# A change to a kernel

A Trainium2 kernel in Tile. Each change is traced through the code before it is run; then its result is given, and at the end why.

## The inputs

From the reference program:

~~~python
kernel_name = 'mk_macaron_d1_jaxref_r8_fdc018'
_drawn_inputs = setup_inputs
def setup_inputs(seed: int=0):
    np.random.seed(seed)
    _w = jnp.asarray
    def _L0_attn_setup():
        import jax, jax.numpy as jnp
        import numpy as np
        D_MODEL = 256
        N_HEADS = 16
        HEAD_DIM = D_MODEL // N_HEADS
        key = jax.random.key(seed)
        ks = jax.random.split(key, 5)
        b, l, d = (2, 256, D_MODEL)
        x = jax.random.normal(ks[0], (b, l, d), dtype=jnp.float32)
        s_qkv = 1.0 / np.sqrt(d)
        W_qkv = jax.random.uniform(ks[1], (3 * d, d), dtype=jnp.float32, minval=-s_qkv, maxval=s_qkv)
        b_qkv = jax.random.uniform(ks[2], (3 * d,), dtype=jnp.float32, minval=-s_qkv, maxval=s_qkv)
        W_out = jax.random.uniform(ks[3], (d, d), dtype=jnp.float32, minval=-s_qkv, maxval=s_qkv)
        b_out = jax.random.uniform(ks[4], (d,), dtype=jnp.float32, minval=-s_qkv, maxval=s_qkv)
        return {'x': x, 'W_qkv': W_qkv, 'b_qkv': b_qkv, 'W_out': W_out, 'b_out': b_out}
    _L0_attn_in = _L0_attn_setup()
    def _L0_ffn_setup():
        import jax, jax.numpy as jnp
        import numpy as np
        HIDDEN = 256
        N_EXPERTS = 8
        N_SHARED = 2
        TOP_K = 2
        MOE_FF = 176
        SHARED_FF = N_SHARED * MOE_FF
        SCALE = 2.5
        BATCH, SEQ = (2, 128)
        key = jax.random.key(seed)
        ks = jax.random.split(key, 8)
        s = 0.02
        return {'hidden_states': jax.random.normal(ks[0], (BATCH, SEQ, HIDDEN), jnp.float32), 'gate_w': jax.random.normal(ks[1], (N_EXPERTS, HIDDEN), jnp.float32) * s, 'shared_wg': jax.random.normal(ks[2], (SHARED_FF, HIDDEN), jnp.float32) * s, 'shared_wu': jax.random.normal(ks[3], (SHARED_FF, HIDDEN), jnp.float32) * s, 'shared_wd': jax.random.normal(ks[4], (HIDDEN, SHARED_FF), jnp.float32) * s, 'exp_wg': jax.random.normal(ks[5], (N_EXPERTS, MOE_FF, HIDDEN), jnp.float32) * s, 'exp_wu': jax.random.normal(ks[6], (N_EXPERTS, MOE_FF, HIDDEN), jnp.float32) * s, 'exp_wd': jax.random.normal(ks[7], (N_EXPERTS, HIDDEN, MOE_FF), jnp.float32) * s}
    _L0_ffn_in = _L0_ffn_setup()
    _d = {'L0_attn_x': _L0_attn_in['x'], 'L0_attn_W_qkv': _L0_attn_in['W_qkv'], 'L0_attn_b_qkv': _L0_attn_in['b_qkv'], 'L0_attn_W_out': _L0_attn_in['W_out'], 'L0_attn_b_out': _L0_attn_in['b_out'], 'L0_ffn_gate_w': _L0_ffn_in['gate_w'], 'L0_ffn_shared_wg': _L0_ffn_in['shared_wg'], 'L0_ffn_shared_wu': _L0_ffn_in['shared_wu'], 'L0_ffn_shared_wd': _L0_ffn_in['shared_wd'], 'L0_ffn_exp_wg': _L0_ffn_in['exp_wg'], 'L0_ffn_exp_wu': _L0_ffn_in['exp_wu'], 'L0_ffn_exp_wd': _L0_ffn_in['exp_wd']}
    _x0 = _d['L0_attn_x']
    _d['L0_attn_x'] = jax.random.normal(jax.random.fold_in(jax.random.key(seed), 1), (4, 1024, 256), dtype=_x0.dtype)
    del _x0
    return _d
def setup_inputs(seed=0):
    import zlib
    import numpy as np
    out = dict(_drawn_inputs(seed))
    spreads = {}
    factors = {'L0_ffn_shared_wg': 2.873,
     'L0_ffn_shared_wu': 2.839,
     'L0_ffn_shared_wd': 2.84,
     'L0_ffn_gate_w': 3.099,
     'L0_ffn_exp_wg': 2.689}
    for name, (base, spread) in spreads.items():
        noise = np.random.default_rng([zlib.crc32(name.encode()), seed]).standard_normal(out[name].shape)
        drawn = base * np.exp(spread * noise) if base else spread * noise
        out[name] = jnp.asarray(drawn.astype(out[name].dtype))
    for name, factor in factors.items():
        out[name] = (out[name] * factor).astype(out[name].dtype)
    return out
~~~

## The kernel

This version passes the check below. Parts that the changes do not touch are left out, as marked.

~~~python
import bisect
from functools import partial
import numpy as np
import concourse.bass as bass
import concourse.tile as tile
from concourse import mybir
from concourse.masks import make_identity
from concourse._compat import with_exitstack
F32 = mybir.dt.float32
F32R = mybir.dt.float32r
BF16 = mybir.dt.bfloat16
F16 = mybir.dt.float16
# ... lines 13 to 19 left out
B, L, D = 4, 1024, 256
T = B * L
NT = T // 128
NX = 8
FF = 176
WBLK = 2432
# ... lines 26 to 28 left out
GROUPS2 = ((0, 16), (16, 16))
# ... lines 30 to 39 left out
POOL_E = "gpsimd"
TURN = 5.0
PUT = 5.8
WEXP = 10.0
# ... lines 44 to 49 left out
AGAIN = 1
# ... lines 51 to 55 left out
AHEAD = 2
# ... lines 57 to 60 left out
LOW = NX * WBLK * 4
ROUTED = 22656
FIXED = True
def bc(ap, shape):
    return ap.to_broadcast(shape)
class Q:
    __slots__ = ("t", "needs", "tags", "eng", "after", "bufs", "mem", "act", "rush")
    def __init__(self, t, needs=(), tags=(), eng="tensor", after=(), bufs=(), mem=(), act=None, rush=0.0):
        self.t, self.needs, self.tags, self.eng, self.after, self.bufs, self.mem = t, needs, tags, eng, after, bufs, mem
        self.act, self.rush = act, rush
class Arena:
# ... lines 72 to 88 left out
    def plan(self, wants):
        blocks, got = list(self.blocks), []
        for key, n, side in wants:
# ... lines 92 to 97 left out
            bisect.insort(blocks, (at, at + n, key))
            got.append((at, at + n, key))
        return blocks, got
class Plan:
    SYNC = 0.07
    def __init__(self):
        self.clock = dict.fromkeys(("tensor", "vector", "scalar", "gpsimd", "sync"), 0.0)
        self.boxes, self.slots, self.done, self.stale, self.home, self.last = {}, [], set(), set(), {}, {}
        self.slot_of = {}
        self.table = None
        self.arena = Arena(ARENA, LOW)
    def box(self, ap):
        name = ap.tensor.name
        home = self.home.get(name)
        dims = ap.ap
        if not isinstance(ap.offset, int):
            return home[0] if home else "wexp", 0, 128, 0, 1 << 40
        step = dims[0][0] if dims[0][0] else 1
        p0, f0 = divmod(ap.offset, step) if dims[0][1] > 1 or step > 1 else (0, ap.offset)
# ... lines 117 to 119 left out
        if home:
            name, f0, f1 = home[0], f0 + home[1], f1 + home[1]
# ... lines 122 to 130 left out
    def touch(self, ap, write, t, eng):
# ... lines 132 to 136 left out
        key = (p0, p1, f0, f1, eng, write)
        bs[key] = max(t, bs.get(key, 0.0))
# ... lines 139 to 142 left out
    def take(self, want, rings):
        self.arena.blocks, ((s, e, _),) = self.arena.plan([want])
        t = max([p[2] for p in self.arena.past if p[0] < e and s < p[1]], default=0.0)
        for r in rings:
            r.base, s = s, s + r.size
            self.boxes[r.key] = {(0, 128, r.base, s, None, True): t}
            self.last[r.key] = t
    def take_part(self, want, ring):
        self.arena.blocks, ((s, e, _),) = self.arena.plan([want])
        t = max([p[2] for p in self.arena.past if p[0] < e and s < p[1]], default=0.0)
        self.boxes.setdefault(ring.key, {})[0, 128, s, e, None, True] = t
        self.last[ring.key] = max(t, self.last.get(ring.key, 0.0))
    def free(self, key, rings):
        i = next(i for i, b in enumerate(self.arena.blocks) if b[2] == key)
        s, e, _ = self.arena.blocks.pop(i)
        self.arena.past.append((s, e, max(self.last[r.key] for r in rings)))
# ... lines 159 to 176 left out
    def start(self, q):
        if any(f not in self.done for f in q.after):
            return None
        if q.mem and self.arena.plan(q.mem) is None:
# ... lines 181 to 184 left out
        for ring in q.bufs:
            if ring.base is not None:
                f0, f1 = ring.span()
                for k, b in self.boxes[ring.key].items():
                    if k[2] < f1 and f0 < k[3]:
                        t = max(t, b + self.SYNC)
        for tag in q.tags:
            free = self.open_slots(tag)
            if not free:
                return None
            t = max(t, min(s[0] for s in free) + self.SYNC)
            if tag != "d":
                room = PSUM_MAX[tag] - sum(s[2] == tag for s in self.slots)
                busy = sorted((s[0] for s in free if s[4] == tag), reverse=True)
# ... lines 199 to 201 left out
    def run(self, streams):
        live = [(g, next(g, None)) for g in streams]
        live = [x for x in live if x[1] is not None]
        while live:
# ... lines 206 to 212 left out
            assert ready, [(g.__name__, q.t, q.after, q.mem) for g, q in live]
# ... lines 214 to 221 left out
class Ordered:
    def __init__(self, tc, plan, name, pin):
        self.tc, self.plan, self.name, self.pin = tc, plan, name, pin
        self.engine, self.last = getattr(tc.nc, name), []
    def cost(self, op, outs, ins, extra):
        def free(a):
# ... lines 228 to 231 left out
        n = max(free(a) for a in outs[:1] + (ins[:1] if self.name != "tensor" else []))
        if self.name == "tensor":
# ... lines 234 to 236 left out
            if dt == F32:
                m = outs[0].ap[0][1]
                first = m > 32 or outs[0].offset // outs[0].ap[0][0] == 0
                return (4 * n / 2400.0 if first else 0.025), 0.126
            if not isinstance(ins[1].offset, int):
# ... lines 242 to 256 left out
    def __getattr__(self, op):
        f = getattr(self.engine, op)
        def call(*a, **k):
            r = f(*a, **k)
            if op == "value_load":
                self.plan.issue(self.name, 0.05, (), a[:1])
            if isinstance(r, bass.BassInstruction):
# ... lines 264 to 266 left out
                if "out" not in k:
                    outs, aps = aps[:1] + outs, aps[1:]
                ins = aps + ins
                off = k.get("in_offset")
                put = k.get("out_offset")
                for o in (off, put):
                    if o is not None:
                        ins.append(o.ap)
                cost, tail = self.cost(op, outs, ins, "bias" in k)
                if op == "activation" and a[2] in (AF.Silu, AF.Exp, AF.Sigmoid) and a[2] != self.plan.table:
                    self.plan.table = a[2]
                    self.plan.clock[self.name] += 1.283
                self.plan.issue(self.name, cost, outs, ins, tail, "dma" in op, put is not None)
                if self.pin:
                    for name in self.last[:1] if put is not None else self.last:
                        self.tc.add_manual_dep(
                            r.ins, name,
                            mybir.DependencyInfo(mybir.DependencyClass.NoSync, mybir.DependencyReason.DATA),
                            reason="order",
                        )
                    self.last = self.last + [r.ins.name] if put is not None else [r.ins.name]
            return r
        return call
class Engines:
    def __init__(self, tc, plan):
        for n in ("tensor", "vector", "scalar", "gpsimd", "sync"):
            setattr(self, n, Ordered(tc, plan, n, n in PIN))
class Ring:
    def __init__(self, net, key, shape, dt, bufs, side="hi"):
        self.net, self.key, self.shape, self.dt, self.bufs, self.side = net, key, shape, dt, bufs, side
        self.words = int(np.prod(shape[1:]))
        self.each = (self.words * mybir.dt.size(dt) + 31) // 32 * 32
        self.base, self.count, self.live, self.made = None, 0, [], {}
    @property
    def size(self):
        return self.each * self.bufs
    def view(self, i):
        i %= self.bufs
        if i not in self.made:
            at = self.base + i * self.each
            t = self.net.hand.alloc_sbuf_tensor_at(f"{self.key}_{i}", list(self.shape), self.dt, offset=self.net.arena + at)
# ... lines 308 to 313 stand in the diff
    def get(self):
        assert self.base is not None, self.key
        i, self.count = self.count, self.count + 1
        if FIXED:
            return self.view(i)
        t = self.net.trial.tile(self.shape, self.dt, name=f"{self.key}_{i}")
        self.net.plan.home[t.tensor.name] = (self.key, self.base + (i % self.bufs) * self.each)
        self.live.append(t.tensor.name)
        if len(self.live) > self.bufs:
            self.net.plan.stale.add(self.live.pop(0))
        return t
    def free(self):
        self.net.plan.stale.update(self.live)
        self.base = None
class Net:
    def __init__(self, ctx, tc, ins, out):
        self.tc = tc
        self.plan = Plan()
        self.nc = Engines(tc, self.plan)
        self.ins, self.out = ins, out
        self.const = ctx.enter_context(tc.tile_pool(name="const", bufs=1))
        self.ps = ctx.enter_context(tc.tile_pool(name="ps", bufs=1, space=PSUM))
        self.dram = ctx.enter_context(tc.tile_pool(name="scratch", bufs=1, space=DRAM))
        self.banks = {}
        for i in range(SHARED + 1):
            p = self.ps.tile([128, 512], F32, name=f"bank{i}")
            slot = [0.0, p, None, i == SHARED, None]
            self.plan.slots.append(slot)
            self.plan.slot_of[p.tensor.name] = slot
        if FIXED:
            self.hand, self.arena = tc.nc, (tc.nc.sbuf_usable_end - ARENA) // 32 * 32
        else:
            self.trial = ctx.enter_context(tc.tile_pool(name="trial", bufs=1))
        self.constants()
    def psum(self, tag):
        slot = min(self.plan.open_slots(tag), key=lambda s: s[0])
        slot[2] = slot[4] = tag
        return slot[1]
    def drop(self, *ps):
        for p in ps:
            self.plan.slot_of[p.tensor.name][2] = None
    def constants(self):
# ... lines 356 to 361 left out
        nc.gpsimd.affine_select(
            out=self.lower, in_=self.ones, pattern=[[1, 128]], compare_op=ALU.is_gt,
            fill=0.0, base=0, channel_multiplier=-1,
# ... lines 365 to 367 left out
        nc.gpsimd.affine_select(
            out=self.cmask[:, 384:512], in_=self.cmask[:, 384:512], pattern=[[-1, 128]],
            compare_op=ALU.is_ge, fill=-1e30, base=0, channel_multiplier=1,
        )
        it = cp.tile([128, 128], I32, name="it")
        nc.gpsimd.iota(it, pattern=[[1, 128]], base=0, channel_multiplier=0)
# ... lines 374 to 378 left out
        nc.gpsimd.iota(ii, pattern=[[128, 2 * NT]], base=0, channel_multiplier=1)
# ... lines 380 to 383 left out
        self.before = cp.tile([128, NX, NX], F32, name="before")
        nc.vector.memset(self.before, 128.0)
        nc.gpsimd.affine_select(
            out=self.before, in_=self.before, pattern=[[1, NX], [-1, NX]], compare_op=ALU.is_gt,
            fill=0.0, base=0, channel_multiplier=0,
# ... lines 389 to 393 left out
class Phase:
    SETS = {}
    def __init__(self, net, key):
        self.net, self.key, self.nc, self.plan, self.ins = net, key, net.nc, net.plan, net.ins
# ... lines 398 to 400 left out
        for group in self.SETS.values():
            for name, spec in group.items():
                self.rings[name] = Ring(net, f"{key}.{name}", *spec)
    def f(self, *a):
        return (self.key,) + a
    def flag(self, *a):
        self.plan.done.add(self.f(*a))
# ... lines 408 to 411 left out
    def g_memory(self, group, t, after=()):
        rings = [self.rings[n] for n in self.SETS[group]]
        want = self.key + group, sum(r.size for r in rings), rings[0].side
        yield Q(t, eng="sync", after=after, mem=(want,))
        self.plan.take(want, rings)
        self.flag("mem", group)
    def free(self, group):
        rings = [self.rings[n] for n in self.SETS[group]]
        self.plan.free(self.key + group, rings)
        for r in rings:
            r.free()
        self.flag("free", group)
    def split(self, hi, lo, src, eng="vector"):
        self.nc.scalar.copy(hi, src)
        getattr(self.nc, eng).tensor_tensor(lo, src, hi.bitcast(F32), ALU.subtract)
# ... lines 427 to 433 left out
    def g_weight(self, t, key, pair, raw, width, count, flag, after=(), scale=None):
        nc = self.nc
        for i in range(count):
            yield Q(t + 0.5 * i, eng="sync", after=after, bufs=self.rg(raw))
            if i == 0:
                hi, lo = (self.sb(p) for p in pair)
            r = self.sb(raw)
            c = slice(i * width, (i + 1) * width)
            nc.sync.dma_start(r[:, 0:width], self.ins[key][:, c])
# ... lines 443 to 445 left out
            self.split(hi[:, c], lo[:, c], r[:, 0:width])
        self.w[flag] = (hi, lo)
        self.flag("w", flag)
    def turned(self, n, xns, w, gate):
        nc = self.nc
        hi = lo = None
        for k in range(2):
# ... lines 453 to 457 left out
            if k == 0:
                hi, lo = self.sb("xth"), self.sb("xtl")
            nc.scalar.copy(hi[:, k, :], p)
            nc.vector.tensor_tensor(lo[:, k, :], p, hi[:, k, :].bitcast(F32), ALU.subtract)
            self.drop(p)
        self.xt[n] = (hi, lo)
# ... lines 464 to 509 left out
def feed_sets(groups, sides, many, again, ahead):
# ... lines 511 to 513 left out
    return last | {
        "dense": dict(
# ... lines 516 to 522 left out
        "wexp": dict(wexp=([128, NX * WBLK], F32R, 1, "lo")),
        "wraw": dict(raw=([128, 608], F32, 2, sides[3])),
# ... lines 525 to 536 left out
            xg=([128, 256], F32, XG, sides[0]), gh=([128, 256], F32R, 3, sides[0]), gl=([128, 256], F32R, 3, sides[0]), rs_=([128, FF], F32, 2, sides[0]),
            hb=([128, 192], F32, 3, sides[0]), ah=([128, 128], F32R, BACK, sides[0]), al=([128, 128], F32R, BACK, sides[0]), rr=([128, 128], F32R, BACK, sides[0]),
            yo=([128, 256], F32, 3, sides[0]),
        ),
        "comb": dict(
            slot=([128, nj], I32, 2, sides[1]), goal=([128, nj], I32, 2, sides[1]), texp=([1, nj], I32, 2, sides[1]),
            wt0=([128, nt], F32, 2, sides[1]), wt1=([128, nt], F32, 2, sides[1]),
            cx=([128, many, 256], F32, ahead, sides[1]), cy=([128, many, 512], F32, 2 if again else 3, sides[1]),
        ),
    }
class FeedForward(Phase):
    def __init__(self, net, key, src, dst, base, ready, mem, late, groups, sides, many, again=0, ahead=3):
        self.SETS, self.groups, self.again, self.ahead = feed_sets(groups, sides, many, again, ahead), groups, again, ahead
        super().__init__(net, key)
        self.src, self.dst, self.base, self.many = src, dst, base, many
        self.xt, self.gu, self.hs, self.rt, self.r, self.seq, self.w, self.late = {}, {}, {}, {}, {}, [], {}, {}
        self.mid = net.dram.tile([T, D], F32, name=f"{key}mid")
        for gi, (t0, nt) in enumerate(groups):
            nj = 2 * nt + NX - 1
            self.rt[gi] = dict(
                gi=gi, t0=t0, nt=nt, nj=nj,
                xnd=net.dram.tile([nt * 128, D], F32, name=f"{key}xnd{gi}"),
                ysd=net.dram.tile([(2 * nt + nj) * 128, D], F32, name=f"{key}ysd{gi}"), puts=[],
            )
        self.chunks = list(range(0, NT, 4))
        start = self.early(len(self.chunks))
        F = self.f
        def when(n):
            after = (F("mem", "dx"),) + ready(4 * n + 3) if n < len(self.chunks) else (F("fetch", len(self.seq) - 1 - HOLDOFF[n - len(self.chunks)]),)
            return self.chunk_at(n) - EARLY, after, ((F("gu", n - 2, 2),) if n > 1 else ())
        def store(t):
            r = next(r for r in self.rt.values() if r["t0"] <= t < r["t0"] + r["nt"])
            return r["xnd"][(t - r["t0"]) * 128:(t - r["t0"] + 1) * 128, :]
        dense = (F("mem", "dense"),)
        self.streams = [
            self.g_memory("dense", base - 20, mem),
            self.g_memory("dx", base - 20, mem + dense),
            self.g_memory("dwr", base - 20, mem + ((F("mem", "dx"),) if sides[2] != "hi" else (F("mem", "route"),))),
            self.g_weights(base),
            self.g_memory("wraw", base - 18, mem + (F("mem", "dwr"),)),
            self.g_memory("routed", base - 18, mem + ((F("mem", "route"), F("free", "wraw"), F("free", "dwr")) if sides[2] != "hi" else ())),
            self.g_memory("comb", base - 19, mem + dense + ((F("w", "sd"),) if sides[2] != "hi" else ())),
            self.g_memory("route", base - 19, mem + (F("mem", "comb"),)),
            self.g_norm(src, self.chunks, when, store, again),
            self.g_gateup(), self.g_glu(), self.g_down(), self.g_experts(base + WEXP, 4.0, mem + dense),
            self.g_fetch(), self.g_routed(), self.g_turn(), self.g_act(), self.g_back(), self.g_out(),
        ]
        if again:
            self.streams.append(self.g_memory("fin", base, mem + (F("free", "wexp"),)))
        for gi, (t0, nt) in enumerate(groups):
            r = self.rt[gi]
            r["at"] = self.early((t0 + nt) // 4)
            r["start"] = max(start, r["at"] + 10)
            start = r["start"] + TILE * r["nj"]
            r["end"] = start
            self.seq += [(r, j) for j in range(r["nj"])]
            self.streams += [self.g_route(gi), self.g_combine(gi)]
    def early(self, n):
        whole = len(self.chunks) - self.again
        return self.base + CHUNK * min(n, whole) + 3.0 * max(0, n - whole)
    def chunk_at(self, n):
        if n < len(self.chunks):
            return self.early(n)
        return self.rt[len(self.groups) - 1]["end"] - LATE + CHUNK * (n - len(self.chunks))
    def passes(self):
        n = len(self.chunks)
        for i, t0 in enumerate(self.chunks):
            yield i, t0, int(i >= n - self.again)
        for i in range(n, n + self.again):
            yield i, self.chunks[i - self.again], 2
    def g_weights(self, base):
        dense = (self.f("mem", "dwr"),)
        yield from self.g_weight(base - 14.1, "sgu", ("sgh", "sgl"), "wr", 768, 2, "sg", dense)
        yield from self.g_weight(base - 4, "sdn", ("sdh", "sdl"), "wr", 768, 1, "sd", dense)
        self.free("dwr")
    def g_experts(self, t0, dt, after):
        nc = self.nc
        ring, each = self.rings["wexp"], WBLK * 4
        ring.base, self.wf = 0, None
        parts = [(e, a) for e in range(NX) for a in (0, 608)]
        held = []
        for n, (e, a) in enumerate(parts + [(NX, 0)]):
            if n < len(parts):
                if a == 0:
                    want = f"{ring.key}{e}", each, e * each
                    yield Q(t0 + dt * n - 4, eng="sync", after=after, mem=(want,))
                    self.plan.take_part(want, ring)
                    if e == NX - 1:
                        self.flag("mem", "wexp")
# ... lines 626 to 639 stand in the diff
        for n, t0, part in self.passes():
            if part == 1:
                yield Q(self.chunk_at(n), tags=("a",), after=(self.f("n", n), self.f("w", "sg")))
                hi, lo = self.xt[n]
                p = self.psum("a")
                ops = []
                for k in range(2):
                    c = slice(k * 768 + 352, k * 768 + 360)
                    wh, wl = (w[:, c] for w in self.w["sg"])
                    ops += [(wh, hi[:, k, :]), (wh, lo[:, k, :]), (wl, hi[:, k, :])]
                self.mm3(p[0:8, :], ops)
                self.gu[n, 2, 0] = p
                self.flag("gu", n, 2)
                continue
            for m in range(3):
                for s in range(2):
                    after = (self.f("n", n), self.f("w", "sg")) + ((self.f("y", len(self.seq) - 1 - KEEP),) if part == 2 else ())
                    yield Q(self.chunk_at(n) + 2.6 * m + 1.3 * s, tags=("a",), after=after)
                    hi, lo = self.xt[n]
                    p = self.psum("a")
                    ops = []
                    for k in range(2):
                        c = slice(k * 768 + (3 * s + m) * 128, k * 768 + (3 * s + m + 1) * 128)
                        wh, wl = (w[:, c] for w in self.w["sg"])
                        ops += [(wh, hi[:, k, :]), (wh, lo[:, k, :]), (wl, hi[:, k, :])]
                    self.mm3(p, ops)
                    self.gu[n, m, s] = p
                self.flag("gu", n, m)
    def g_glu(self):
        nc = self.nc
        for n, t0, part in self.passes():
            for m in (2,) if part == 1 else range(3):
                at = self.chunk_at(n) + 2.6 * m + 2.6 if part != 1 else self.chunk_at(n) + 1.5
                scores = m == 2 and part != 2
                yield Q(at, eng="scalar", after=(self.f("gu", n, m),), act=AF.Silu if part != 1 else None,
                        bufs=self.rg(*((["s"] if part != 1 else []) + (["lg"] if scores else []))))
                g = self.gu.pop((n, m, 0))
                if scores:
                    lg = self.sb("lg")
                    nc.scalar.copy(lg, g[0:8, :] if part == 1 else g[96:104, :])
                if part == 1:
                    self.drop(g)
                else:
                    u = self.gu.pop((n, m, 1))
                    s = self.sb("s")
                    nc.scalar.activation(s, g, AF.Silu)
                    self.drop(g)
                    yield Q(at + 0.5, needs=(s, u), eng="vector")
                    nc.vector.tensor_tensor(s, s, u, ALU.mult)
                    self.drop(u)
                    full = n - 1 if part == 0 else n - 1 - self.again * (n == len(self.chunks))
                    yield Q(at + 1.0, needs=(s,), eng="scalar", after=(self.f("down", full),) if n and (m or self.rings["hh"].bufs < 4) else (), bufs=self.rg("hh", "hl"))
                    a, b = self.sb("hh"), self.sb("hl")
                    nc.scalar.copy(a, s)
                    (nc.gpsimd if m in POOL_H else nc.vector).tensor_tensor(b, s, a.bitcast(F32), ALU.subtract)
                    self.hs[n, m] = (a, b)
                    self.flag("h", n, m)
                if scores:
                    yield from self.scores(t0, lg, at)
# ... lines 699 to 714 left out
    def g_down(self):
        nc = self.nc
        ahead, many = [], self.many
        todo = [(n, t0, i) for n, t0, part in self.passes() if part != 1 for i in range(4)]
        late = len(self.chunks)
        def load(n, t0, i):
            t = t0 + i
            yield Q(self.chunk_at(n) + 8.5 + i, eng="sync", after=(self.f("n", n),), bufs=self.rg("xr") if n < late or t % many == 0 else ())
            if n < late or t % many == 0:
                self.xr = self.sb("xr")
            x = self.xr[:, 0 if n < late else t % many, :]
# ... lines 726 to 728 left out
        for k, (n, t0, i) in enumerate(todo):
# ... lines 730 to 746 left out
            ring, x = ahead.pop(0)
# ... lines 748 to 750 left out
            if n < late:
                yield Q(at + 1.4, needs=(x,), eng="sync")
                nc.sync.dma_start(self.mid[(t0 + i) * 128:(t0 + i + 1) * 128, :], x)
            elif (t0 + i) % many == many - 1:
                self.late[t0 + i + 1 - many] = ring
                self.flag("late", t0 + i + 1 - many)
            if more and i == 3:
                yield from load(*todo[k + 1])
        yield Q(at, eng="sync", after=(self.f("scores", len(self.groups) - 1),) + ((self.f("x", "done", len(self.groups) - 1),) if self.again else ()))
        self.free("dense")
        self.free("dx")
    def g_route(self, gi):
        nc, net = self.nc, self.net
        R = partial(Q, rush=NEAR)
        r = self.rt[gi]
        nt, nj, at = r["nt"], r["nj"], r["at"] - RUSH
# ... lines 767 to 773 left out
        yield R(at, eng="scalar", after=(self.f("logits", gi), self.f("mem", "route")) + ((self.f("routed", gi - 1),) if gi else ()))
# ... lines 775 to 797 left out
        yield R(at, needs=(oh,), eng=V)
        nc.vector.memset(both[:, nt, :], 0.0)
        nc.vector.tensor_tensor(both[:, 0:nt, :], oh[:, 0], oh[:, 1], ALU.add)
        yield R(at, needs=(both,), tags=("m",))
# ... lines 802 to 809 left out
        yield R(at, needs=(pc,), eng=V)
        nc.vector.tensor_tensor(cmp_, bc(pc[:, n8:n8 + NX, None], S4), bc(net.steps[:, None, 0:nt + 1], S4), ALU.is_gt)
        yield R(at, needs=(cmp_,), eng=V)
        nc.vector.tensor_reduce(tiles, cmp_, AX.X, ALU.add)
        prod, start, ends = sm("prod", NX, NX), sm("start", NX), sm("ends", NX)
        yield R(at, needs=(tiles,), eng=V)
        nc.vector.tensor_tensor(prod, net.before, bc(tiles[:, None, :], [128, NX, NX]), ALU.mult)
        yield R(at, needs=(prod,), eng=V)
        nc.vector.tensor_reduce(start, prod, AX.X, ALU.add)
        pos = sc
        yield R(at, needs=(start,), eng=V)
# ... lines 821 to 825 left out
        yield R(at, needs=(sc,), eng=V)
        nc.vector.tensor_tensor(t2, bc(pos[:, None, :, :], [128, 2, nt, NX]), oh, ALU.mult)
        yield R(at, needs=(tmp,), eng=V)
        nc.vector.tensor_reduce(posf, t2, AX.X, ALU.add)
        yield R(at, needs=(posf,), eng=V)
# ... lines 831 to 834 left out
        yield R(at, needs=(posi,), eng=V)
        nc.vector.tensor_scalar(hii, posi, 7, None, ALU.arith_shift_right)
        yield R(at, needs=(hii,), eng=V)
        nc.vector.tensor_copy(hif, hii)
        yield R(at, needs=(hif,), eng=V)
        nc.vector.scalar_tensor_tensor(lof, hif, -128.0, posf, ALU.mult, ALU.add)
        pv = None
        for k in range(2):
            for a in range(0, nt, 4):
# ... lines 844 to 847 left out
                raw = oi[:, :, k]
                if k + a == 0:
                    nc.gpsimd.memset(oi[:, :, 2], 0.0)
                nc.vector.tensor_tensor(raw, bc(net.iota_h[:, None, 0:nj], S5), bc(hif[:, k, c, None], S5), ALU.is_equal)
                nc.vector.tensor_tensor(oi[:, :, 1 - k], raw, bc(val[:, c, None], S5), ALU.mult)
# ... lines 853 to 862 left out
        yield R(at, needs=(pv,), eng=V)
# ... lines 864 to 868 left out
        yield R(at, needs=(inv,), eng=V)
# ... lines 870 to 872 left out
        yield R(at, needs=(inv,), eng=V)
        nc.vector.tensor_tensor(full, inv[:, 0], inv[:, 2], ALU.add)
        yield R(at, needs=(full, spare), eng=V)
        nc.vector.scalar_tensor_tensor(spare, full, 1.0, spare, ALU.subtract, ALU.mult)
        nc.vector.scalar_tensor_tensor(full, inv[:, 1], 2.0, inv[:, 2], ALU.mult, ALU.add)
        yield R(at, needs=(full, spare), eng=V)
        nc.vector.scalar_tensor_tensor(goal[:, 0:nj], spare, 2.0 * mid, full, ALU.add, ALU.add)
        te = sm("te", nj, NX)
        yield R(at, eng=V)
        nc.vector.tensor_tensor(te, bc(net.iota[0:1, 0:nj, None], [1, nj, NX]), bc(ends[0:1, None, :], [1, nj, NX]), ALU.is_ge)
        tj = sm("tj", nj)
        yield R(at, eng=V, needs=(te,))
        nc.vector.tensor_reduce(tj, te, AX.X, ALU.add)
        yield R(at, eng=V, needs=(tj,))
        nc.vector.tensor_scalar(tj, tj, float(NX - 1), float(WBLK), ALU.min, ALU.mult)
        texp = self.sb("texp")
        yield R(at, eng=V, needs=(tj,))
# ... lines 890 to 908 left out
        if gi == len(self.groups) - 1:
            self.free("route")
    def g_fetch(self):
        nc = self.nc
        for n, (r, j) in enumerate(self.seq):
            after = (self.f("slot", r["gi"]), self.f("mem", "routed")) + ((self.f("turn", n - XG),) if n >= XG else ())
# ... lines 915 to 922 left out
    def g_routed(self):
        nc, n = self.nc, len(self.seq)
        f = self.f
        for i in range(-2, n + BACK):
            r, j = self.seq[min(max(i, 0), n - 1)]
            at = r["start"] + TILE * (j + min(i, 0) + max(0, i - n + 1))
            if 0 <= i < n:
                yield Q(at, after=(f("g", i), f("texp", r["gi"]), f("wexp")))
                hi, lo = self.r.pop((i, "g"))
                yield Q(at, tags=("a",), needs=(lo,))
                ev = nc.tensor.value_load(r["texp"][0:1, j:j + 1], min_val=0, max_val=(NX - 1) * WBLK)
                gu = self.psum("a")
                ops = []
                for k in range(2):
                    c = slice(k * 128, (k + 1) * 128)
                    wh = self.wf[:, bass.ds(ev + (GH + k * 352), 352)]
                    wl = self.wf[:, bass.ds(ev + (GL + k * 352), 352)]
                    ops += self.cross(hi[:, c], lo[:, c], wh, wl)
                self.mm3(gu[:, 0:352], ops)
                self.r[i, "u"] = (gu, ev)
                self.flag("u", i)
            m = i - BACK
            if 0 <= m:
                yield Q(at + 0.9, after=(f("b", m),))
                wf = self.wf
                ah, al, rr, ev = self.r.pop((m, "o"))
                yield Q(at + 0.9, tags=("d",), needs=(al, rr))
                y = self.psum("d")
                self.mm3(y[:, 0:256], self.cross(ah, al, wf[:, bass.ds(ev + AH, 256)], wf[:, bass.ds(ev + AL, 256)])
                         + [(rr, wf[:, bass.ds(ev + RH, 256)]), (rr[0:64, :], wf[0:64, bass.ds(ev + RL, 256)])])
# ... lines 953 to 963 left out
            if 0 <= i - 1 < n:
                yield Q(at + 1.6, after=(f("hr", i - 1),))
                h, ev = self.r.pop((i - 1, "h"))
# ... lines 967 to 970 left out
                self.r[i - 1, "q"] = (p, ev)
                self.flag("o", i - 1)
        ring = self.rings["wexp"]
        for e in range(NX):
            self.plan.free(f"{ring.key}{e}", [ring])
        ring.free()
        self.flag("free", "wexp")
    def g_turn(self):
        nc = self.nc
        for n, (r, j) in enumerate(self.seq):
# ... lines 981 to 983 left out
            hi, lo = self.sb("gh"), self.sb("gl")
            yield Q(at - 2.0, eng="scalar", needs=(p,))
            nc.scalar.copy(hi, p[:, 0:256])
            nc.vector.tensor_tensor(lo, p[:, 0:256], hi.bitcast(F32), ALU.subtract)
            self.drop(p)
            self.r[n, "g"] = (hi, lo)
            self.flag("g", n)
    def g_act(self):
        nc, hb = self.nc, []
        for n, (r, j) in enumerate(self.seq):
            at = r["start"] + TILE * j
            yield Q(at + 0.9, eng="scalar", after=(self.f("u", n),), bufs=self.rg("rs_"))
            gu, ev = self.r.pop((n, "u"))
# ... lines 997 to 1006 left out
            self.r[n, "h"] = (h, ev)
            self.flag("hr", n)
    def g_back(self):
        nc = self.nc
        for n, (r, j) in enumerate(self.seq):
            at = r["start"] + TILE * j
            yield Q(at + 3.7, eng="scalar", after=(self.f("o", n),) + ((self.f("y", n - BACK),) if n >= BACK else ()), bufs=self.rg("ah", "al", "rr"))
            p, ev = self.r.pop((n, "q"))
# ... lines 1015 to 1021 left out
            self.r[n, "o"] = (ah, al, rr, ev)
            self.flag("b", n)
    def g_out(self):
        nc = self.nc
        for n, (r, j) in enumerate(self.seq):
# ... lines 1027 to 1038 left out
            group = f"{self.key}put{r['gi']}"
# ... lines 1040 to 1045 left out
        self.free("routed")
    def g_combine(self, gi):
# ... lines 1048 to 1050 left out
        before = ((self.f("x", "done", gi - 1),) if gi else ()) + (self.f("routed", gi),)
        final = gi == len(self.groups) - 1
        kept = NT - 4 * self.again
        ring, ready = ("fy", (self.f("mem", "fin"),)) if final and self.again else ("cy", ())
        def load(t):
# ... lines 1056 to 1060 left out
            held = "cx" if len(xs) < self.ahead or ring == "cy" else "fx"
# ... lines 1062 to 1068 left out
        for i, t in enumerate(steps):
            while len(ys) < min(len(steps), i + (2 if ring == "cy" else len(steps))):
                k = len(ys)
                yield Q(xs[0][0] - 3 + 2.0 * k, eng="sync", after=before + ready + (self.f("ys", gi),), bufs=self.rg(ring))
                y = self.sb(ring)
# ... lines 1074 to 1081 left out
            while ring == "fy" and len(xs) < len(steps):
# ... lines 1083 to 1088 left out
        if final:
            self.free("comb")
    def add(self, r, t, x, y, at, rows):
        nc = self.nc
        if x is None:
            yield Q(at + 5, eng="vector", after=(self.f("late", r["t0"] + t),))
            x = self.late.pop(r["t0"] + t)
# ... lines 1096 to 1103 left out
class Attention(Phase):
    SETS = {
# ... lines 1106 to 1121 left out
        "va1": dict(va1=([128, 8, VW], F32, 1, "lo")),
        "max": dict(junk=([128, 512], BF16, 2), m1=([128, 16], F32, 4), m2=([128, 16], F32, 4), mb=([128, 3, 16], BF16, 2),
                    m3=([128, 48], F32, 2), mr=([48, 128], BF16, 2)),
        "pt": dict(pt=([128, 4, 512], F32, 3, "lo"), ev=([128, 512], F32, 2, "lo")),
# ... lines 1126 to 1128 left out
    def __init__(self, net, key, src, dst, base, ready, mem, late):
        super().__init__(net, key)
        self.src, self.dst, self.base = src, dst, base
        self.xt, self.w, self.va, self.ot, self.st, self.rows, self.ev = {}, {}, {}, {}, {}, {}, {}
        self.sq, self.sk = {}, {}
        F = self.f
        def when(n):
            b, c = divmod(n, 2)
            return self.at(4 * b + NORM_AT + 0.5 * c), (F("mem", "ln"),) + ready(8 * b + 4 * c + 3), ((F("xfree", b - 1),) if b else ())
# ... lines 1138 to 1140 left out
        last = mem
        for i, g in enumerate(order):
            self.streams.append(self.g_memory(g, t - 10 + 0.1 * i, last))
            last = (F("mem", g),)
        for i, g in enumerate(["slot1", "slot2", "va0", "pt", "va1", "out"]):
            self.streams.append(self.g_memory(g, t - 9 + 0.1 * i, last + late))
            last = (F("mem", g),)
# ... lines 1148 to 1150 left out
        wr = (F("mem", "wr"),)
# ... lines 1152 to 1159 left out
    def at(self, u):
        return self.base + UNIT * u
    def g_bias(self, t):
        nc = self.nc
        yield Q(t, eng="sync", after=(self.f("mem", "wr"),))
# ... lines 1165 to 1170 left out
        yield Q(t + 4, eng="sync", after=(self.f("w", "wv"), self.f("mem", "wo")))
# ... lines 1172 to 1179 left out
        raw = self.sb("wr")
        hi, lo = self.sb("woh"), self.sb("wol")
        nc.sync.dma_start(raw, self.ins["wo"])
        yield Q(t + 7, eng="vector", needs=(raw,))
        self.split(hi, lo, raw)
        self.w["wo"] = (hi, lo)
        yield Q(t + 9, tags=("m",), needs=(bvb, raw))
        p = self.psum("m")
        for k in range(2):
            nc.tensor.matmul(p[:, 0:256], lhsT=bvb[:, k * 128:(k + 1) * 128], rhs=raw[:, k * 256:(k + 1) * 256], start=(k == 0), stop=(k == 1))
# ... lines 1190 to 1192 left out
        self.free("wr")
        self.flag("w", "wo")
    def g_slots(self):
        nc = self.nc
        for i in range(NSTK):
            yield Q(self.at(i - 2.2), eng="gpsimd", after=(self.f("mem", f"slot{i}"),))
# ... lines 1199 to 1203 left out
    def g_qk(self):
        nc = self.nc
        for b in range(B):
            st = None
            for j in range(4):
                for c in range(2):
                    at = self.at(4 * b + QK_AT) + QK_STEP * (2 * j + c) - (0 if b else HEAD)
                    after = (self.f("n", 2 * b + c), self.f("w", "wq"), self.f("bqk"), self.f("mem", "qk"))
                    yield Q(at, tags=("m",), after=after + ((self.f("stacked", 4 * b - 1),) if b else ()))
                    if st is None:
                        st = self.st[b] = [self.sb(f"st{i}") for i in range(3)]
                    hi, lo = self.xt[2 * b + c]
                    p = self.psum("m")
                    ops = []
                    for k in range(2):
                        w = slice(k * 512 + j * 128, k * 512 + (j + 1) * 128)
                        wh, wl = (x[:, w] for x in self.w["wq"])
                        ops += [(wh, hi[:, k, :]), (wh, lo[:, k, :]), (wl, hi[:, k, :])]
# ... lines 1222 to 1233 left out
    def g_stack(self):
        nc = self.nc
        for u in range(16):
# ... lines 1237 to 1245 left out
            self.flag("stacked", u)
        self.free("qk")
    def g_v(self):
        nc = self.nc
        for b in range(B):
            for t in range(8):
                at = self.at(4 * b + V_AT) + V_STEP * t
                after = (self.f("n", 2 * b + t // 4), self.f("w", "wv"), self.f("mem", f"va{b % 2}")) + ((self.f("values", b - 2),) if b > 1 else ())
# ... lines 1254 to 1257 left out
                hi, lo = self.xt[2 * b + t // 4]
# ... lines 1259 to 1261 left out
                for k in range(2):
                    wh, wl = (w[:, k * 256:(k + 1) * 256] for w in self.w["wv"])
                    ops += self.cross(hi[:, k, c], lo[:, k, c], wh, wl)
# ... lines 1265 to 1272 left out
        self.free("w")
        self.free("ln")
    def g_max(self):
        nc = self.nc
        total = sum(65 + 133 * (q + 1) + (65 if q > 3 else 0) for q in range(8)) * 4.0
        for u in range(16):
            k = 0.0
            for c in range(2):
                m = None
                for qi in range(4 * c, 4 * c + 4):
                    parts = [qi + 1] if qi < 4 else [4, qi - 3]
                    for h in range(4):
                        for pi, pn in enumerate(parts):
                            at = self.at(u - LEAD + k / total) - (0 if u else HEAD)
                            needs = () if u % NSTK not in self.sq else (self.sq[u % NSTK][0:96], self.sk[u % NSTK][0:96])
                            yield Q(at, needs=needs, tags=("b",), after=(self.f("stacked", u), self.f("mem", "max")) + ((self.f("max", u - 2, c),) if u > 1 else ()))
# ... lines 1289 to 1307 left out
    def g_rows(self):
# ... lines 1309 to 1339 left out
        self.free("max")
    def g_attend(self):
# ... lines 1342 to 1345 left out
        for (u, c, kb), w in list(zip(seq, cost)) + [((16, 0, 0), 512)]:
            t = self.at(acc / per)
            d = UNIT * w / per
            if u < 16:
                pt = None
                for h0 in (0, 2):
                    needs = () if u % NSTK not in self.sq else (self.sq[u % NSTK][:, c], self.sk[u % NSTK][:, kb // 4])
                    yield Q(t + 0.18 * h0 * d, needs=needs, tags=("a",), after=(self.f("max", u, c), self.f("mem", "pt")), act=AF.Exp)
                    if pt is None:
                        pt = self.sb("pt")
                    self.probs(u, c, kb, pt, h0)
                    yield Q(t + (0.18 * h0 + 0.1) * d, tags=("a",), act=AF.Exp)
                    self.probs(u, c, kb, pt, h0 + 1)
            if (c, kb) == (1, 7):
                self.flag("probs", u)
                if u > 12:
                    self.free(f"slot{u % NSTK}")
            if prev is not None:
# ... lines 1364 to 1366 left out
                if last:
                    if prev[0] % 4 == 3 and prev[1]:
                        self.flag("values", prev[0] // 4)
                        if prev[0] > 8:
                            self.free(f"va{prev[0] // 4 % 2}")
                    after = (self.f("tail", prev[0] - 1, prev[1]),) if prev[0] else ()
                    yield Q(t + VALUES_AT * d + 0.3, needs=(self.av,), eng="scalar", after=after, bufs=self.rg("ev"))
                    ev = self.sb("ev")
                    self.nc.scalar.copy(ev, self.av)
                    self.drop(self.av)
                    self.ev[prev[0], prev[1]] = (ev, t + 0.6 * d)
                    self.flag("ev", prev[0], prev[1])
            if u < 16:
                prev = (u, c, kb, pt)
            acc += w
    def probs(self, u, c, kb, pt, h):
# ... lines 1383 to 1388 left out
        nc.scalar.activation(pt[:, h, 0:n], s[:, 0:n], AF.Exp)
        self.drop(s)
        if kb >= 4 * c and h % 2:
            nc.gpsimd.affine_select(out=pt[:, h - 1:h + 1, 0:128], in_=pt[:, h - 1:h + 1, 0:128], pattern=[[0, 2], [1, 128]],
                                    compare_op=ALU.is_ge, fill=0.0, base=0, channel_multiplier=-1)
    def values(self, u, c, kb, pt):
# ... lines 1395 to 1399 left out
        for h in range(4):
            col = ((u % 4) * 4 + h) * 17
            nc.tensor.matmul(self.av[32 * h:32 * h + 32, 512 - n:512], lhsT=self.va[b][:, kb, col:col + 32],
                             rhs=pt[:, h, 0:n], start=(kb == 0), stop=(kb == nk - 1), skip_group_check=True)
    def g_tail(self):
        nc = self.nc
        for u in range(16):
            b = u // 4
            for c in range(2):
                yield Q(self.at(u + TAIL_AT), after=(self.f("ev", u, c), self.f("mem", "out")))
                ev, at = self.ev.pop((u, c))
                yield Q(at + TAIL_AT * UNIT + 1, needs=(ev,), tags=("m",))
                p = self.psum("m")
                for i in range(4):
                    nc.tensor.transpose(p[:, i * 128:(i + 1) * 128], ev[:, i * 128:(i + 1) * 128], self.ident)
                self.flag("tail", u, c)
                if (u, c) == (15, 1):
                    self.free("pt")
# ... lines 1418 to 1430 left out
    def g_project(self):
# ... lines 1432 to 1438 left out
        for i in range(NT):
# ... lines 1440 to 1445 left out
            x = ahead.pop(i)
            yield Q(at, needs=(x,), tags=("m",), after=(self.f("attn", b, t // 4), self.f("w", "wo")))
            ot = self.ot[b, t // 4]
            nc.gpsimd.tensor_tensor(x, x, self.bo, ALU.add)
            p = self.psum("m")
            for k in range(2):
                nc.tensor.transpose(p[:, k * 128:(k + 1) * 128], ot[:, t % 4, k * 128:(k + 1) * 128], self.ident)
            if t % 4 == 3:
                self.flag("proj", b, t // 4)
            yield Q(at + 0.5, needs=(p,), eng="scalar", bufs=self.rg("oh", "ol"))
            hi, lo = self.sb("oh"), self.sb("ol")
            nc.scalar.copy(hi, p[:, 0:256])
            nc.vector.tensor_tensor(lo, p[:, 0:256], hi.bitcast(F32), ALU.subtract)
            self.drop(p)
            yield Q(at + 1.2, needs=(lo,), tags=("m",))
            y = self.psum("m")
            ops = []
            wh, wl = self.w["wo"]
            for k in range(2):
                c, w = slice(k * 128, (k + 1) * 128), slice(k * 256, (k + 1) * 256)
                ops += self.cross(hi[:, c], lo[:, c], wh[:, w], wl[:, w])
            self.mm3(y[:, 0:256], ops)
            yield Q(at + 1.8, needs=(y,), eng="vector")
            nc.vector.tensor_tensor(x, x, y[:, 0:256], ALU.add)
            self.drop(y)
            yield Q(at + 2.3, needs=(x,), eng="sync")
            nc.sync.dma_start(self.dst[i * 128:(i + 1) * 128, :], x)
            self.flag("x", i)
        self.free("out")
        self.free("wo")
TA = 290.0
TF = 15.5
@with_exitstack
def macaron(ctx, tc, ins, out, stages=3):
    net = Net(ctx, tc, ins, out)
    x1 = net.dram.tile([T, D], F32, name="x1") if stages > 1 else out
    f1 = FeedForward(net, "f", ins["x"], x1, 20.0, lambda t: (), (), (), GROUPS1, (LOW, LOW + ROUTED, "hi", "hi"), 1)
    streams = f1.streams
    if stages > 1:
        x2 = net.dram.tile([T, D], F32, name="x2") if stages > 2 else out
        att = Attention(net, "a", x1, x2, TA, lambda t: (f1.f("x", t),), (f1.f("free", "dense"),), (f1.f("y", len(f1.seq) - 1),))
        streams = streams + att.streams
    if stages > 2:
        f2 = FeedForward(net, "g", x2, out, att.at(TF), lambda t: (att.f("x", t),), (att.f("stacked", 15),), (att.f("ev", 15, 1),), GROUPS2, (LOW, "hi", 34816, LOW + ROUTED), 2, AGAIN, AHEAD)
        streams = streams + f2.streams
    net.plan.run(streams)
def layout(i):
    f = {k: np.ascontiguousarray(v) for k, v in i.items()}
    ca = np.ascontiguousarray
    def kmaj(w):
        return w.reshape(w.shape[0] // 128, 128, w.shape[1]).transpose(1, 0, 2)
    a = {"x": f["L0_attn_x"].reshape(T, D)}
    wg, wu, wd = f["L0_ffn_shared_wg"], f["L0_ffn_shared_wu"], f["L0_ffn_shared_wd"]
    z24 = np.zeros((24, D), np.float32)
    z8 = np.zeros((8, D), np.float32)
    sgu = np.concatenate([wg, f["L0_ffn_gate_w"], z24, wu, z8, z24], 0)
    a["sgu"] = ca(kmaj(sgu.T).reshape(128, 1536))
    sdn = np.concatenate([wd.T, np.zeros((32, D), np.float32)], 0)
    a["sdn"] = ca(kmaj(sdn).reshape(128, 768))
    W, bias = f["L0_attn_W_qkv"], f["L0_attn_b_qkv"]
    order = []
    for j in range(4):
        for u in range(4):
            for qk in range(2):
                h = 4 * u + j
                order += list(range(qk * 256 + h * 16, qk * 256 + h * 16 + 16))
    order = np.array(order)
    a["wqk"] = ca(kmaj(W[order].T).reshape(128, 1024))
    a["bqk"] = ca(bias[order].reshape(4, 128).T)
    a["wv"] = ca(kmaj(W[512:].T).reshape(128, 512))
    a["bvt"] = ca(bias[512:].reshape(2, 128).T)
    a["wo"] = ca(kmaj(f["L0_attn_W_out"].T).reshape(128, 512))
    a["bo"] = f["L0_attn_b_out"].reshape(1, 256)
    eg, eu, ed = f["L0_ffn_exp_wg"], f["L0_ffn_exp_wu"], f["L0_ffn_exp_wd"]
    gu = np.concatenate([eg, eu], 1).transpose(0, 2, 1).reshape(NX, 2, 128, 352).transpose(2, 0, 1, 3).reshape(128, NX, 704)
    dn = ed.transpose(2, 0, 1)
    da = dn[0:128]
    z16 = np.zeros((16, NX, 256), np.float32)
    dr = np.concatenate([dn[128:], z16, dn[128:], z16], 0)
    a["wexp"] = ca(np.concatenate([gu, da, dr], 2))
    return a
def kernel(**inputs):
    import concourse.bacc as _bacc
    from concourse.bass_utils import run_bass_kernel_spmd as _run
    nc = _bacc.Bacc("TRN2", target_bir_lowering=False, num_devices=1)
    arrays = layout(inputs)
    ins = {k: nc.dram_tensor(f"in_{k}", v.shape, mybir.dt.from_np(v.dtype), kind="ExternalInput").ap()
# ... lines 1533 to 1538 left out
~~~

## The check

Each version is built for the chip and then run in the instruction-level simulator with its race detector on. The run must end, and the outputs must be finite and agree with the reference within bounds. A version can fail by a data race, a semaphore race, a deadlock, NaN or inf, wrong values, a read of memory that it has not written, or a refusal by the build. The simulator fills memory that was never written with NaN and refuses most reads of bytes that still belong to an earlier tile. Tile gives a tile its slot at its first write; tiles of one tag take their slots in the order in which the code first writes them, while other ready work may be reordered; a deadlock over slots is found when the kernel is built.

## Change 1, to the kernel above

~~~diff
--- before.py
+++ after.py
@@ -308,6 +308,10 @@
             self.net.plan.home[t.name] = (self.key, at)
             self.made[i] = t.ap()
         return self.made[i]
+    def part(self, at, words):
+        t = self.net.hand.alloc_sbuf_tensor_at(f"{self.key}_at{at}", [128, words], self.dt, offset=self.net.arena + at)
+        self.net.plan.home[t.name] = (self.key, at)
+        return t.ap()
     def span(self):
         at = self.base + (self.count % self.bufs) * self.each
         return at, at + self.each
@@ -626,14 +630,16 @@
                 yield Q(t0 + dt * n - 4, eng="sync", after=(self.f("mem", "wraw"),), bufs=self.rg("raw"))
                 if self.wf is None:
                     self.wf = self.sb("wexp")
-                    w = self.wf.rearrange("p (e f) -> p e f", e=NX)
+                    w = [self.wf[:, i * WBLK:(i + 1) * WBLK] for i in range(NX)]
+                    if FIXED:
+                        w[:NX - 1] = [ring.part(i * each, WBLK) for i in range(NX - 1)]
                 raw = self.sb("raw")
                 nc.sync.dma_start(raw, self.ins["wexp"][:, e, a:a + 608])
                 held.append((e, a, raw))
             if n:
                 e, a, raw = held.pop(0)
                 yield Q(t0 + dt * (n - 1), needs=(raw,), eng="vector")
-                self.split(w[:, e, a:a + 608], w[:, e, 1216 + a:1824 + a], raw, POOL_E)
+                self.split(w[e][:, a:a + 608], w[e][:, 1216 + a:1824 + a], raw, POOL_E)
         self.free("wraw")
         self.flag("wexp")
     def g_gateup(self):
~~~

### Trace

1. The hunks, in order.
- Hunk 1 adds `Ring.part(at, words)`: an SBUF tensor `{key}_at{at}` of shape `[128, words]` at `self.net.arena + at`, entered in `plan.home`.
- Hunk 2 turns `w` from a rearranged view of `self.wf` into a list of eight access patterns; with `FIXED` true, entries 0 to 6 become separate tensors from `ring.part`, and entry 7 stays a slice of `self.wf`.
- Hunk 2 also makes `split` write `w[e][:, ...]` in place of `w[:, e, ...]`. No PSUM bank, pool tag or DMA changes.

2. Addresses. `each = WBLK * 4` = 9728 bytes, a multiple of 32 (304 × 32). `ring.base = 0`, so `self.wf` is `view(0)` at `arena + 0`, with 8 × 2432 = 19456 words = 77824 bytes, equal to `LOW`. Part 0 covers bytes 0 to 9728, part 3 covers 29184 to 38912, part 6 covers 58368 to 68096, and the slice for e = 7 covers words 17024 to 19456, bytes 68096 to 77824. These match `want = f"{ring.key}{e}", each, e * each`. The bytes are the ones written before, and no space is added.

3. Names. The ring key is `f"{key}.{name}"`, giving `f.wexp_at0` to `f.wexp_at58368` and the same under `g.`; the whole view is `f.wexp_0`. No two coincide. Does the allocator refuse a tensor overlapping a live one? `Ring.view` uses the same call with a free offset and never releases its tensors; the allocator's own code is left out, so no refusal follows from printed lines.

4. Columns. Trip n = 0 loads (0, 0) and splits nothing. Trip n = 1 splits (0, 0): hi 0:608, lo 1216:1824. Trip n = 2 splits (0, 608): hi 608:1216, lo 1824:2432. Trip n = 8 splits (3, 608) into part 3. Trips 15 and 16 split e = 7 into the slice of `self.wf`. Every block is filled over all 2432 columns, within the part's width.

5. Operands. Parts carry `self.dt`, F32R, in SBUF with 128 partitions. `nc.scalar.copy(hi, src)` writes SBUF, and the gpsimd `tensor_tensor(lo, src, hi.bitcast(F32), ...)` reads and writes SBUF only, so the PSUM ban on GpSimd is not touched. The gpsimd read of `hi` follows the scalar write under one tensor name, which gives Tile its edge.

6. Plan model. `home[t.name] = (self.key, at)` maps a part's box to the ring key at offset `at`, the same range as before, provided the left-out lines of `box` scale words to bytes. The Python plan, `needs=(raw,)` and `flag("wexp")` keep the emission order; these flags emit no semaphore.

7. Readers. `g_routed` reads `self.wf[:, bass.ds(ev + (GH + k * 352), 352)]` and `wf[:, bass.ds(ev + AH, 256)]`, with `ev` between 0 and 7 × 2432 = 17024. Who writes those bytes under the name `wexp_0`? Before the change, all 32 split instructions did. After it only four do: the two copies and two subtracts for e = 7. Routed tiles are sorted by expert, so tile j = 0 normally has `ev` = 0 and reads bytes 0 to 9728 through `wexp_0`, written only as `wexp_at0`.

8. Is that read ordered anyway? The matmul names another tensor than the part writes, and whether Tile gives it an edge to them is left open here. With a register offset it depends on the e = 7 writes, the last splits emitted. Scalar copies for e < 7 precede those for e = 7 on ScalarE, whose queue the Trainium skill, "PSUM — Partial Sum Buffer", calls strict FIFO; `Ordered` pins that order only for engines in `PIN`, which is left out. On GpSimd each core keeps its own partitions in order, and the skill's "GPSIMD Engine Reference" warns that consecutive instructions are no barrier across cores; completion of the last one needs all eight cores. If Tile gives no such edge, the arrangement leans on this chain. That would be queue order, not a semaphore on each part write, though each hi copy is waited on by its own subtract. A race here is possible, not certain.

9. Ownership of the bytes. The check refuses most reads of bytes that still belong to another tile. At the first routed matmul for any expert below 7, the last writer of the bytes is tensor `f.wexp_at{e*9728}` and the reader names `f.wexp_0`, which has never written them. This mismatch is independent of schedule and data, since some tokens route to experts 0 to 6. No printed line rewrites those bytes under `wexp_0`.

10. Reuse. After `free`, phase `g` writes `g.wexp_at*` over bytes used earlier by other rings. Whether overlap across names is synchronized lies in builder code left out; this place is reached only after phase `f` has run its routed matmuls.

11. Weighing. Addresses, columns and operands close. The faults left are the name mismatch of step 9, present on every schedule, and the possibly thin ordering of step 8, which the FIFO chain probably covers. If the builder tracks hand-placed tensors by address, both vanish and the version passes, as values are unchanged. The forecast is a refused read at the first `self.wf[:, bass.ds(...)]` matmul in phase `f`, with a data race second.

Verdict before the run: it reads memory that it has not written, or goes out of bounds (chance of passing: 42 in 100).

### Result

The version read memory that it had not written, or went out of bounds.

~~~text
RuntimeError: Attempt to read data for sbuf tensor f.wexp_0_132 (id: 29) accessed memory that's potentially conflicting with
  - f.wexp_at0_133 (line 312, id: 30)
~~~

## Trying a fix

Step 9 found it: f.wexp_0_132 (id 29) is the reader and f.wexp_at0_133 (id 30) the writer. A register-chosen expert needs one tensor across all experts, so two separately placed tensors, each holding half of every expert's columns, must serve writers and readers alike.

~~~diff
--- before.py
+++ after.py
@@ -616,22 +616,23 @@
     def g_experts(self, t0, dt, after):
         nc = self.nc
-        ring, each = self.rings["wexp"], WBLK * 4
+        ring, each = self.rings["wexp"], WBLK * 2
         ring.base, self.wf = 0, None
-        parts = [(e, a) for e in range(NX) for a in (0, 608)]
+        parts = [(e, a) for a in (0, 608) for e in range(NX)]
         held = []
         for n, (e, a) in enumerate(parts + [(NX, 0)]):
             if n < len(parts):
-                if a == 0:
-                    want = f"{ring.key}{e}", each, e * each
-                    yield Q(t0 + dt * n - 4, eng="sync", after=after, mem=(want,))
-                    self.plan.take_part(want, ring)
-                    if e == NX - 1:
-                        self.flag("mem", "wexp")
+                want = f"{ring.key}{n}", each, n * each
+                yield Q(t0 + dt * n - 4, eng="sync", after=after, mem=(want,))
+                self.plan.take_part(want, ring)
+                if n == len(parts) - 1:
+                    self.flag("mem", "wexp")
                 yield Q(t0 + dt * n - 4, eng="sync", after=(self.f("mem", "wraw"),), bufs=self.rg("raw"))
                 if self.wf is None:
-                    self.wf = self.sb("wexp")
-                    w = [self.wf[:, i * WBLK:(i + 1) * WBLK] for i in range(NX)]
+                    half = NX * WBLK // 2
                     if FIXED:
-                        w[:NX - 1] = [ring.part(i * each, WBLK) for i in range(NX - 1)]
+                        self.wf = [ring.part(i * NX * each, half) for i in range(2)]
+                    else:
+                        whole = self.sb("wexp")
+                        self.wf = [whole[:, i * half:(i + 1) * half] for i in range(2)]
                 raw = self.sb("raw")
                 nc.sync.dma_start(raw, self.ins["wexp"][:, e, a:a + 608])
@@ -640,5 +641,6 @@
                 e, a, raw = held.pop(0)
                 yield Q(t0 + dt * (n - 1), needs=(raw,), eng="vector")
-                self.split(w[e][:, a:a + 608], w[e][:, 1216 + a:1824 + a], raw, POOL_E)
+                w, o = self.wf[a // 608], e * (WBLK // 2)
+                self.split(w[:, o:o + 608], w[:, o + 608:o + 1216], raw, POOL_E)
         self.free("wraw")
         self.flag("wexp")
@@ -891,5 +893,5 @@
         nc.vector.tensor_reduce(tj, te, AX.X, ALU.add)
         yield R(at, eng=V, needs=(tj,))
-        nc.vector.tensor_scalar(tj, tj, float(NX - 1), float(WBLK), ALU.min, ALU.mult)
+        nc.vector.tensor_scalar(tj, tj, float(NX - 1), float(WBLK // 2), ALU.min, ALU.mult)
         texp = self.sb("texp")
         yield R(at, eng=V, needs=(tj,))
@@ -937,11 +939,11 @@
                 hi, lo = self.r.pop((i, "g"))
                 yield Q(at, tags=("a",), needs=(lo,))
-                ev = nc.tensor.value_load(r["texp"][0:1, j:j + 1], min_val=0, max_val=(NX - 1) * WBLK)
+                ev = nc.tensor.value_load(r["texp"][0:1, j:j + 1], min_val=0, max_val=(NX - 1) * (WBLK // 2))
                 gu = self.psum("a")
                 ops = []
                 for k in range(2):
                     c = slice(k * 128, (k + 1) * 128)
-                    wh = self.wf[:, bass.ds(ev + (GH + k * 352), 352)]
-                    wl = self.wf[:, bass.ds(ev + (GL + k * 352), 352)]
+                    wh = self.wf[k][:, bass.ds(ev + 0, 352)]
+                    wl = self.wf[k][:, bass.ds(ev + 608, 352)]
                     ops += self.cross(hi[:, c], lo[:, c], wh, wl)
                 self.mm3(gu[:, 0:352], ops)
@@ -951,10 +953,10 @@
             if 0 <= m:
                 yield Q(at + 0.9, after=(f("b", m),))
-                wf = self.wf
+                wa, wb = self.wf
                 ah, al, rr, ev = self.r.pop((m, "o"))
                 yield Q(at + 0.9, tags=("d",), needs=(al, rr))
                 y = self.psum("d")
-                self.mm3(y[:, 0:256], self.cross(ah, al, wf[:, bass.ds(ev + AH, 256)], wf[:, bass.ds(ev + AL, 256)])
-                         + [(rr, wf[:, bass.ds(ev + RH, 256)]), (rr[0:64, :], wf[0:64, bass.ds(ev + RL, 256)])])
+                self.mm3(y[:, 0:256], self.cross(ah, al, wa[:, bass.ds(ev + 352, 256)], wa[:, bass.ds(ev + 960, 256)])
+                         + [(rr, wb[:, bass.ds(ev + 352, 256)]), (rr[0:64, :], wb[0:64, bass.ds(ev + 960, 256)])])
                 self.r[m, "y"] = y
                 self.flag("y", m)
@@ -978,5 +980,5 @@
                 self.flag("o", i - 1)
         ring = self.rings["wexp"]
-        for e in range(NX):
+        for e in range(2 * NX):
             self.plan.free(f"{ring.key}{e}", [ring])
         ring.free()
@@ -1529,5 +1531,5 @@
     z16 = np.zeros((16, NX, 256), np.float32)
     dr = np.concatenate([dn[128:], z16, dn[128:], z16], 0)
-    a["wexp"] = ca(np.concatenate([gu, da, dr], 2))
+    a["wexp"] = ca(np.concatenate([gu[:, :, 0:352], da, gu[:, :, 352:704], dr], 2))
     return a
 def kernel(**inputs):
~~~

Every routed read now names a tensor that wrote its bytes. The two tensors end at 38912 and 77824 bytes, within LOW; the largest column end is 8512 + 960 + 256 = 9728, exactly the tensor's width. Placement by bytes stays separate, now in two pieces and sixteen claims. Remaining risks are left-out uses of wf or of the old stride, and a changed plan order meeting a slot deadlock. A pass is likelier than not. Chance of passing: 77 in 100.

The patched version passed the check.

The run confirms that the refused read is gone and the outputs agree with the reference; no hunk ran alone, and the patched version was not run on a chip. It cures the fault: reads and writes share two tensors. "must serve" is too strong: one tensor over all experts also meets the ownership rule. Given up are the separate tensors per expert, so each half is one tensor for Tile's waits.

## Why change 1 failed

The rule comes from the check and the message: most reads through one tensor, this matmul's among them, are refused where the bytes belong to another tensor, even at equal addresses.

Before the change every split wrote through `self.wf`, so the routed reads named the tensor that had written their bytes.

On a chip the addresses and values match, so harm depends on whether the part writes are ordered before the matmul (not run).

The trace in hindsight. Steps 7 and 9 hold and decided it. The result settles step 3, since the build accepted the overlapping tensors, and the ownership doubt in step 11: the simulator refused the read although the addresses agree. Step 11's claim that tracking by address in the builder would make the mismatch vanish is unsupported, as the refusal is the simulator's. Steps 8 and 10 left open how overlapping names are ordered. Tile orders accesses to tensors that `alloc_sbuf_tensor_at` placed on shared bytes under different names like overlapping accesses to one tensor, even on different bytes. By that rule the first write through `wexp_0`, for e = 7, waits for the part writes, although they are on other bytes. Step 6 still rests on left-out lines of `box`. Within one phase of the patched version no other part tensor overlaps the tensor that is read.

To carry over. When a change gives hand-placed SBUF bytes a second tensor name, list every reader of those bytes, register-offset slices included, and check that each reads under the name that last wrote them.
